# A change to a kernel

A Trainium2 kernel in raw Bass. Each change is traced through the code before it is run; then its result is given, and at the end why.

## The inputs

From the reference program:

~~~python
kernel_name = 'mk_vit_tower_d1_tok_img768_r4_3ce28e'
~~~

The reference program's inputs, by name, type and shape:

~~~text
x: float32 [64, 3, 64, 64]
L0_tok_gamma: float32 [3840]
L0_tok_beta: float32 [3840]
L0_tok_W: float32 [3840, 192]
L0_tok_b: float32 [192]
L0_attn_W_qkv: float32 [192, 576]
L0_attn_b_qkv: float32 [576]
L0_attn_W_proj: float32 [192, 192]
L0_attn_b_proj: float32 [192]
L0_attn_W_gp: float32 [192, 49]
L0_attn_alpha: float32 []
L0_ffn_v_w: float32 [192]
L0_ffn_v_b: float32 []
L0_ffn_gate_w: float32 [192, 8]
L0_ffn_gate_b: float32 [8]
L0_ffn_w1: float32 [8, 192, 768]
L0_ffn_b1: float32 [8, 768]
L0_ffn_w2: float32 [8, 768, 192]
L0_ffn_b2: float32 [8, 192]
L0_ffn_out_w: float32 [2, 192]
L0_ffn_out_b: float32 [192]
L0_ffn_bk_scale: float32 [192]
~~~

## The kernel

This version passes the check below. Parts that the changes do not touch are left out, as marked.

~~~python
from contextlib import ExitStack
import concourse.bass as bass
from concourse import mybir
F32 = mybir.dt.float32
F32R = mybir.dt.float32r
BF16 = mybir.dt.bfloat16
I32 = mybir.dt.int32
U32 = mybir.dt.uint32
ACT = mybir.ActivationFunctionType
ALU = mybir.AluOpType
AX = mybir.AxisListType
P = 128
IMAGES, PLACES, D = 64, 16, 192
TOKENS = IMAGES * PLACES
TILES = TOKENS // P
HALF = TILES // 2
SPLIT = 2
HT = HALF * P
LO = 128
HI = D - LO
SHIFTS = 5
FEATURES = 3840
CHUNKS = 8
# ... lines 24 to 28 left out
EDGE = 96
CROWS = [P] * INNER + [EDGE] * 2
GROUPS = 49
VG = D + GROUPS
VGE = VG + VG % 2
E, F = 8, 768
FC = F // P
FH = F // 2
TOP = 2
BLOCKS = (TOP * TOKENS - E) // P + E
EVEN = BLOCKS + BLOCKS % 2
# ... lines 40 to 46 stand in the diff
C_EXP = 512
C_THR = C_EXP + E
C_RESET = C_THR + E
C_BLK = C_RESET + E * TILES
C_BLK128 = C_BLK + BCOLS
C_TILE = C_BLK128 + BCOLS
C_PART = C_TILE + TOP * TILES
C_OFF = C_PART + 1
C_ALL = C_OFF + P
def tower(nc, pixels, mult_w, edge_w, gammas_betas, tok_b, wqkv, wpg, b_proj, alpha, gate, w1, bias1, w2, b2, spec_w, bk,
          consts, out):
    hn2_rows = nc.dram_tensor("hn2_rows", (TOKENS, D), F32, kind="Internal").ap()
    with ExitStack() as ctx:
        def sb(name, shape, dt=F32):
            return ctx.enter_context(nc.sbuf_tensor(name, shape, dt))
        def sem(name):
            return ctx.enter_context(nc.semaphore(name))
        bank = [ctx.enter_context(nc.psum_tensor(f"bank{i}", [P, 512], F32)) for i in range(5, 8)]
        psT = ctx.enter_context(nc.psum_tensor("psT", [P, 4, 512], F32))
        psE = ctx.enter_context(nc.psum_tensor("psE", [P, 512], F32))
        b0, b1, b2k, b3 = (psT[:, i, :] for i in range(4))
# ... lines 68 to 74 stand in the diff
            tah, tal, tbb, tbh = (lent.enter_context(nc.sbuf_tensor(n, [P, TOKENS], F32R))
# ... lines 76 to 91 stand in the diff
        sqsum = part[1]
        We = part[2].rearrange("p (a n) -> p a n", a=2)[0:EDGE]
        weff = part[3].rearrange("p (a n) -> p a n", a=CHUNKS)
        bacc = part[4]
        one = part[5]
        gb = sb("gb", [P, (2 * SHIFTS + 1) * CHUNKS])
        gam, bet = (gb[:, i * CHUNKS * SHIFTS:(i + 1) * CHUNKS * SHIFTS].rearrange("p (c s) -> p c s", c=CHUNKS)
                    for i in range(2))
        mult = gb[:, 2 * CHUNKS * SHIFTS:]
        tokb = sb("tokb", [P, D])
        g_sb = sb("g_sb", [P, D])
        bw_sb = sb("bw_sb", [P, D])
        st = sb("st", [P, 12, TILES])
        takes = [4 * TILES * P, TILES * D, TILES * D, TILES * GROUPS, TOKENS, 3 * D]
        attn = sb("attn", [P, max(sum(takes), E * FC * D)])
        spot = [attn[:, sum(takes[:i]):sum(takes[:i + 1])] for i in range(len(takes))]
        w2s = attn[:, 0:E * FC * D].rearrange("p (a n) -> p a n", n=D)
        h = spot[1].rearrange("p (t d) -> p t d", t=TILES)
        hb = sb("hb", [P, TILES, D])
        hn = sb("hn", [P, TILES, D])
        ttmp = hn
        bn6 = sb("bn6", [P, TILES, 6])
        mv = sb("mv", [P, TILES, 2])
        rstd = sb("rstd", [P, TILES])
        var = sb("var", [P, TILES])
        sd = sb("sd", [P, TILES])
        warm = sb("warm", [P, 1])
# ... lines 119 to 124 stand in the diff
        wpb = sb("wpb", [HI, VG])
        wvTa = sb("wvTa", [P, D + 1])
        wvTb = sb("wvTb", [HI, D + 1])
        wga = sb("wga", [P, VG])
        wgb = sb("wgb", [HI + 1, VG])
        bpr = sb("bpr", [P, D])
        qk = sb("qk", [P, 4, TOKENS])
        q0, k0, q1, k1 = qk[:, 0], qk[:, 1], qk[0:HI, 2], qk[0:HI, 3]
        hg = qk[:, 0, 0:F]
        hT = qk[:, 1, 0:F].rearrange("p (c n) -> p c n", n=P)
# ... lines 135 to 161 left out
        before = sb("before", [P, E * TILES])
# ... lines 163 to 202 left out
        xah = sb("xah", [P, P], F32R)
        xan = sb("xan", [P, P], F32R)
        xal = sb("xal", [P, P], F32R)
        xbb = sb("xbb", [P, P], F32R)
        xbh = sb("xbh", [P, P], F32R)
# ... lines 208 to 214 left out
        half = [slice(0, HALF), slice(HALF, TILES)]
        cols = [slice(0, HT), slice(HT, TOKENS)]
        names = """s_cst s_gb s_tokb s_qkv s_wp s_bpr s_alpha s_gate s_sw d_b1 d_bias s_w2 s_bk v_weff a_sq
            v_chain v_one v_acc t_sum v_h p_hb pe_hT a_hT pe_qk a_q v_qk pe_vg a_vp a_gelu v_gsub
# ... lines 219 to 222 left out
            p_pass v_sq p_done d_lo p_b1 v_xl t_col p_clear a_q1 p_q1 a_g1 p_g1 a_t v_t v_cw
            p_cw pe_wtab v_wslot d_base p_tabr v_gid v_gwm a_vps a_g a_hi v_blk a_tabr a_top v_top a_hn
            v_nmr v_hnb v_var a_sd v_off pe_sc p_lo p_grow""".split()
        S = {n: sem(n) for n in names}
        d_x = [sem(f"d_x{c}") for c in range(CHUNKS)]
        d_wa = [sem(f"d_wa{i}") for i in range(PAIRS)]
        d_wb = [sem(f"d_wb{i}") for i in range(PAIRS)]
        d_w = [sem(f"d_w{c}") for c in range(CHUNKS)]
        block = ctx.enter_context(nc.Block())
        @block.sync
        def _(sp):
            sp.dma_start(gb[:, :], gammas_betas).then_inc(S["s_gb"], 16)
            for c in ORDER:
                k = CROWS[c]
                if c < INNER:
                    sp.dma_start(Wt[:, c, :, :], mult_w[c]).then_inc(d_w[c], 16)
                else:
                    sp.dma_start(We[:, c - INNER, :], edge_w[c - INNER]).then_inc(d_w[c], 16)
                sp.dma_start(X[0:k, c, :], pixels[c, 0:k, :]).then_inc(d_x[c], 16)
            sp.dma_start(cst[:, :], consts).then_inc(S["s_cst"], 16)
            sp.dma_start(tokb[:, :], tok_b.partition_broadcast(P)).then_inc(S["s_tokb"], 16)
            sp.dma_start(wqa[:, :], wqkv[0:LO]).then_inc(S["s_qkv"], 16)
            sp.dma_start(wqb[:, :], wqkv[LO:]).then_inc(S["s_qkv"], 16)
            sp.dma_start(wpa[:, :], wpg[0:LO]).then_inc(S["s_wp"], 16)
            sp.dma_start(wpb[:, :], wpg[LO:]).then_inc(S["s_wp"], 16)
            sp.dma_start(bpr[:, :], b_proj.partition_broadcast(P)).then_inc(S["s_bpr"], 16)
            sp.dma_start(sig[:, 0:1], alpha.partition_broadcast(P)).then_inc(S["s_alpha"], 16)
            sp.dma_start(wgate[:, :], gate[0:LO]).then_inc(S["s_gate"], 16)
            sp.dma_start(wgateb[:, :], gate[LO:]).then_inc(S["s_gate"], 16)
            sp.dma_start(last_w[0:E, :], b2).then_inc(S["s_sw"], 16)
# ... lines 253 to 271 stand in the diff
                sp.dma_start(w2s[:, e * FC:(e + 1) * FC, :],
                             w2[e].rearrange("(p c) d -> p c d", c=FC)).then_inc(S["s_w2"], 16)
            sp.wait_ge(S["p_ones"], 4)
            sp.wait_ge(S["v_feat"], 1)
            for r in range(2):
                sp.dma_start(rows_last[E + r:E + r + 1, :].rearrange("r (b n) -> r b n", n=PLACES),
                             z[:, r, :]).then_inc(S["d_feat"], 16)
            for f in range(2):
                sp.wait_ge(S["v_out"], 2 * f + 2)
                sp.dma_start(out[f * HT:(f + 1) * HT].rearrange("(t p) d -> p t d", p=P),
                             hb[:, half[f], :]).then_inc(S["d_base"], 16)
            sp.wait_ge(S["d_base"], 32)
        @block.gpsimd
        def _(pool):
            pool.memset(hnTb[HI:HI + 1, :], 1.0).then_inc(S["p_ones"], 1)
            pool.wait_ge(S["p_ones"], 1)
            pool.memset(xbh[HI:P, :].bitcast(F32), 1.0).then_inc(S["p_ones"], 1)
            pool.wait_ge(S["p_ones"], 2)
            pool.memset(scales[:, :], 1.0).then_inc(S["p_ones"], 1)
            pool.wait_ge(S["p_ones"], 3)
            pool.memset(tbh[HI:P, :].bitcast(F32), 1.0).then_inc(S["p_clear"], 1)
# ... lines 293 to 303 stand in the diff
                pool.wait_ge(S[done], 1)
                pool.tensor_tensor(bl[0:HI], src_b[0:HI], bb[0:HI].bitcast(F32), ALU.subtract).then_inc(S[done], 1)
                pool.wait_ge(S[done], 2)
                pool.tensor_tensor(bl[96:97], src_b[HI:HI + 1], bl[HI:HI + 1].bitcast(F32),
# ... lines 308 to 324 stand in the diff
            for f in range(2):
                pool.tensor_tensor(hb[:, half[f], :], h[:, half[f], :],
# ... lines 327 to 341 stand in the diff
            def grown(ins):
                done[0] += 1
                ins.then_inc(S["p_grow"], 1)
                pool.wait_ge(S["p_grow"], done[0])
            def grow_chain(start, stop):
                for n in range(start, stop):
                    w = n + 1
                    pool.tensor_tensor(step[:, w:], grow[:, n, w:], grow[:, n + 1, w:], ALU.add)
                    grown(pool.tensor_scalar(grow[:, n + 2, w:], grow[:, n + 1, w - 1:WIDE - 1], slope[:, n:n + 1],
                                             None, ALU.mult))
# ... lines 352 to 366 left out
            inner = pool.value_load(nblk[0:1, 1:2], min_val=TOP * TOKENS // P // 2 - 5, max_val=EVEN // 2 - 5)
            last_row = pool.to_reg(TOKENS - 1)
            def gather_rows(rows, index, landed):
                pool.indirect_dma_start(rows[:, :], None, hn2_rows,
                                        bass.IndirectOffsetOnAxis(index, 0)).then_inc(landed, 16)
            def gather(b, parity, index, copied):
# ... lines 373 to 377 left out
                gather_rows(xg[parity], index, S[f"d_xg{parity}"])
            def scatter(b, index, rows, earlier):
# ... lines 380 to 384 left out
                pool.indirect_dma_start(out, bass.IndirectOffsetOnAxis(index, 0), rows[:, :], None,
# ... lines 386 to 394 left out
            pool.tensor_tensor(cwr[:, 0, :], weight, cwb[:, 0, :], ALU.subtract).then_inc(S["p_cw"], 1)
# ... lines 396 to 398 left out
            pool.tensor_tensor(cwr[:, 1, :], cwr[:, 0, :], cwb[:, 1, :], ALU.subtract).then_inc(S["p_cw"], 1)
# ... lines 400 to 427 left out
        def _(act):
            for i, c in enumerate(ORDER):
                act.wait_ge(d_x[c], 16)
                if i >= 2:
                    act.wait_ge(S["v_sq"], i)
                k = CROWS[c]
                act.activation(Xsq[0:k, i % 2, :], X[0:k, c, :], ACT.Square).then_inc(S["a_sq"], 1)
            def high_parts(src_a, src_b, ah, bb, bl, done):
                act.activation(ah, src_a, ACT.Copy).then_inc(S[done], 1)
                act.activation(bb[0:HI], src_b[0:HI], ACT.Copy).then_inc(S[done], 1)
# ... lines 438 to 444 stand in the diff
            act.wait_ge(S["t_col"], 1)
            act.activation(g_sb[:, :], b5[:, 0:D], ACT.Copy).then_inc(S["a_g"], 1)
            def deviation(f, turn):
                act.wait_ge(S["v_var"], turn)
                act.activation(sd[:, half[f]], var[:, half[f]], ACT.Sqrt).then_inc(S["a_sd"], 1)
            def norm_rows(src, f):
# ... lines 451 to 464 stand in the diff
            def mixed_weights():
                act.wait_ge(S["pe_wg"], 1)
# ... lines 467 to 472 stand in the diff
                act.activation(tah[:, cols[f]], bank_a, ACT.Copy).then_inc(S["a_t"], 1)
                act.wait_ge(S["pe_hT"], 2 * f + 2)
# ... lines 475 to 491 stand in the diff
                act.activation(vp[:, half[f], :].rearrange("p (a b) g -> p a b g", b=2), vg[:, :, :, 0:D],
                               ACT.Copy).then_inc(S["a_vp"], 1)
            def take_q(f):
                act.wait_ge(S["pe_qk"], 3 * f + 1)
                act.activation(q0[:, cols[f]], b0, ACT.Copy).then_inc(S["a_q"], 1)
            def take_k(f):
                act.wait_ge(S["pe_qk"], 3 * f + 2)
                act.activation(k0[:, cols[f]], b1, ACT.Copy).then_inc(S["a_q"], 1)
            def group_gelu(f):
                act.wait_ge(S["pe_vg"], f + 1)
                act.activation(gw[:, half[f], :].rearrange("p (a b) g -> p a b g", b=2), vg[:, :, :, D:VG],
# ... lines 503 to 506 left out
            def take_groups(f):
                act.wait_ge(S["pe_gwT"], f + 1)
                act.activation(gwT[:, cols[f]], (b0, b1)[f][0:GROUPS, :], ACT.Copy).then_inc(S["a_gwT"], 1)
            def share_values(f):
                act.wait_ge(S["a_vp"], f + 1)
                act.activation(vps[:, half[f], :], vp[:, half[f], :], ACT.Copy,
                               scale=sig[:, 3:4]).then_inc(S["a_vps"], 1)
# ... lines 514 to 516 left out
            def take_weights(f):
                act.wait_ge(S["pe_AT"], f + 1)
                act.activation(AT[:, half[f], :].rearrange("p t n -> p (t n)"), (b0, b1)[f],
                               ACT.Copy).then_inc(S["a_AT"], 1)
# ... lines 521 to 524 left out
            take_values(0)
            take_q(1)
            act.wait_ge(S["s_alpha"], 16)
            act.activation(sig[:, 1:2], sig[:, 0:1], ACT.Exp, scale=-1.0).then_inc(S["a_sig"], 1)
            group_exp(0)
            take_k(1)
            group_gelu(1)
            take_values(1)
            take_groups(0)
            group_exp(1)
            act.wait_ge(S["v_sig"], 1)
# ... lines 536 to 554 stand in the diff
                norm_rows(hb, f)
                act.wait_ge(S["v_hnb"], f + 3)
                act.wait_ge(S["a_hn"], (f + 3) * (HALF - SPLIT))
# ... lines 558 to 568 stand in the diff
            for d in range(2):
                act.dma_start(v2[d * IMAGES:(d + 1) * IMAGES, :],
                              vT[:, :].rearrange("t (b n) -> t b n", n=PLACES)).then_inc(S["d_v"], 16)
            act.wait_ge(S["v_lsub"], 1)
            act.activation(pr[:, :, :], lg[:, :, :], ACT.Exp).then_inc(S["a_lexp"], 1)
            act.wait_ge(S["v_top"], 1)
            act.activation(best[:, :, :], best[:, :, :], ACT.Exp).then_inc(S["a_top"], 1)
            act.wait_ge(S["v_blk"], 1)
            act.activation(tabr[:, :, 0, :], ohblk[:, :, :], ACT.Copy,
                           scale=cst[:, C_PART:C_PART + 1]).then_inc(S["a_tabr"], 1)
            act.wait_ge(S["p_ones"], 4)
            for f in range(2):
                act.wait_ge(S["pe_combT"], f + 1)
                act.activation(rows_last[0:E, cols[f]], (b5, b6)[f][0:E, :], ACT.Copy).then_inc(S["a_combT"], 1)
            act.wait_ge(S["v_emap"], 1)
            n = act.value_load(nblk[0:1, 0:1], min_val=TOP * TOKENS // P, max_val=EVEN)
            def high_x(b):
                act.activation(xan[:, :], b7[:, 0:P], ACT.Copy, scale=-1.0).then_inc(S["a_xh"], 1)
                act.activation(xbb[0:HI, :], b7[0:HI, P:2 * P], ACT.Copy, scale=-1.0).then_inc(S["a_xh"], 1)
                act.wait_ge(S["a_xh"], b * 4 + 2)
                act.activation(xah[:, :], xan[:, :].bitcast(F32), ACT.Copy, scale=-1.0).then_inc(S["a_xh"], 1)
                act.activation(xbh[0:HI, :], xbb[0:HI, :].bitcast(F32), ACT.Copy, scale=-1.0).then_inc(S["a_xh"], 1)
            def gelu(part):
                rows = slice(part * FH // FC, (part + 1) * FH // FC)
                act.activation(hg.rearrange("p (c n) -> p c n", c=FC)[:, :, rows],
                               (b0, b1)[part][:, 0:FH].rearrange("p (n c) -> p c n", c=FC),
# ... lines 595 to 613 left out
        def _(dve):
# ... lines 615 to 624 left out
            def effective(c, i, done):
                dst = weff[:, c, 0:D]
                if i == 0:
                    ins = dve.tensor_scalar(dst, Wt[:, c, 0, :], gam[:, c, 0:1], None, ALU.mult)
                else:
                    dve.wait_ge(S["v_weff"], done)
                    ins = dve.scalar_tensor_tensor(dst, Wt[:, c, i, :], gam[:, c, i:i + 1], dst, ALU.mult, ALU.add)
                ins.then_inc(S["v_weff"], 1)
            def shifted(rows, k, c, i, done):
                dve.wait_ge(S["v_acc"], done)
                dve.scalar_tensor_tensor(bacc[0:k], rows, bet[0:k, c, i:i + 1], bacc[0:k], ALU.mult,
# ... lines 636 to 643 left out
            made = added = 0
            for n, c in enumerate(ORDER):
                dve.wait_ge(d_w[c], 16)
                if c < INNER:
                    for i in range(SHIFTS):
                        effective(c, i, made)
                        made += 1
# ... lines 651 to 653 left out
                else:
                    dve.tensor_scalar(weff[0:EDGE, c, 0:D], We[:, c - INNER, :], gam[0:EDGE, c, 0:1], None,
                                      ALU.mult).then_inc(S["v_weff"], 1)
                    made += 1
# ... lines 658 to 661 left out
            sum_squares(CHUNKS - 1)
# ... lines 663 to 667 left out
            dve.wait_ge(S["t_sum"], 1)
# ... lines 669 to 673 left out
            link(dve.scalar_tensor_tensor(st[:, 2, :], b4[:, 0:TILES], 1.0 / FEATURES, st[:, 1, :],
                                          ALU.mult, ALU.subtract))
# ... lines 676 to 680 left out
            dve.wait_ge(S["a_g"], 1)
            link(dve.tensor_tensor(bw_sb[:, :], b6[:, 0:D], tokb[:, :], ALU.add))
            def make_h(f):
                for t in range(f * HALF, (f + 1) * HALF):
                    ins = dve.scalar_tensor_tensor(ttmp[:, t, :], g_sb[:, :], st[:, 4, t:t + 1], bw_sb[:, :],
                                                   ALU.mult, ALU.add)
                link(ins)
                for t in range(f * HALF, (f + 1) * HALF):
                    ins = dve.scalar_tensor_tensor(h[:, t, :], tv[t][:, 0:D], st[:, 3, t:t + 1], ttmp[:, t, :],
                                                   ALU.mult, ALU.add)
# ... lines 691 to 696 stand in the diff
                for t in range(f * HALF, (f + 1) * HALF):
                    ins = dve.bn_stats(bn6[:, t, :], src[:, t, :])
                link(ins)
                for t in range(f * HALF, (f + 1) * HALF):
                    ins = dve.bn_aggr(mv[:, t, :], bn6[:, t, :])
                link(ins)
                dve.tensor_scalar(var[:, half[f]], mv[:, half[f], 1], EPS, None, ALU.add).then_inc(S["v_var"], 1)
                if between:
                    between()
                dve.wait_ge(S["a_sd"], turn)
# ... lines 707 to 710 left out
                for t in range(f * HALF, f * HALF + SPLIT):
                    ins = dve.tensor_scalar(hn[:, t, :], src[:, t, :], mv[:, t, 0:1], rstd[:, t:t + 1],
                                            ALU.subtract, ALU.mult)
                ins.then_inc(S["v_hnb"], 1)
            def low_rows(f, bank_a):
                dve.wait_ge(S["a_t"], 3 * f + 2)
                dve.tensor_tensor(tal[:, cols[f]], bank_a, tah[:, cols[f]].bitcast(F32), ALU.subtract)
                dve.tensor_tensor(tbb[HI:P, cols[f]], b6[0:HI, :], tbb[0:HI, cols[f]].bitcast(F32),
                                  ALU.subtract).then_inc(S["v_t"], 1)
# ... lines 720 to 722 left out
            low_rows(0, b7)
# ... lines 724 to 728 left out
            def groups_less_max(f):
# ... lines 730 to 732 left out
                dve.tensor_tensor(g, g, gred[:, 0, half[f]].unsqueeze(2).broadcast_to([P, HALF, GROUPS]),
                                  ALU.subtract).then_inc(S["v_gsub"], 1)
# ... lines 735 to 759 left out
            def masked_scores(f):
                dve.wait_ge(S["pe_sc"], f + 1)
                link(dve.scalar_tensor_tensor(tt[:, half[f], :], (b7, b4)[f].rearrange("p (t n) -> p t n", n=P), SCALE,
                                              gwm[:, half[f], :], ALU.mult, ALU.mult))
            def less_max(f):
# ... lines 765 to 768 left out
                dve.tensor_tensor(c, c, cred[:, 0, half[f]].unsqueeze(2).broadcast_to([P, HALF, PLACES]),
                                  ALU.subtract).then_inc(S["v_csub"], 1)
# ... lines 771 to 799 left out
            take_low_rows(1, b1)
# ... lines 801 to 816 left out
            dve.tensor_tensor(lg[:, :, :].rearrange("p (f t) e -> p f t e", f=2), gv[:, :, :, 0:E],
                              by(m8[:, :, 0]).unsqueeze(3).broadcast_to([P, 2, HALF, E]),
                              ALU.subtract).then_inc(S["v_lsub"], 1)
            dve.tensor_tensor(best[:, :, :], m8[:, :, 0:TOP].rearrange("p t j -> p j t"),
                              m8[:, :, 0].unsqueeze(1).broadcast_to([P, TOP, TILES]),
                              ALU.subtract).then_inc(S["v_top"], 1)
# ... lines 823 to 829 left out
            dve.tensor_tensor(fl(rank[:, :, :]), fl(incl[:, :, :]), tot, ALU.subtract)
# ... lines 831 to 835 left out
            link(dve.tensor_tensor(blk[:, 2, :], blk[:, 1, :], blk[:, 0, :], ALU.subtract))
# ... lines 837 to 869 left out
            dve.tensor_scalar(gid[:, :], gidr[:, :], TOKENS - 1, None, ALU.bitwise_and).then_inc(S["v_gid"], 1)
# ... lines 871 to 913 left out
            def low_x(b):
                dve.wait_ge(S["a_xh"], b * 4 + 2)
                dve.scalar_tensor_tensor(xal[:, :], b7[:, 0:P], -1.0, xan[:, :].bitcast(F32), ALU.mult, ALU.subtract)
                dve.scalar_tensor_tensor(xbb[HI:P, :], b7[0:HI, P:2 * P], -1.0, xbb[0:HI, :].bitcast(F32), ALU.mult,
                                         ALU.subtract).then_inc(S["v_xl"], 1)
            def take_h(b):
                for part in range(2):
                    dve.wait_ge(S["pe_hgT"], b * 2 + part + 1)
                    dve.tensor_copy(hT[:, 3 * part:3 * part + 3, :].rearrange("p c n -> p (c n)"),
                                    (b2k, b3)[part][:, 0:FH]).then_inc(S["v_hgT"], 1)
# ... lines 924 to 927 left out
            def take_y(b, parity, earlier):
                dve.wait_ge(S["d_scatter"], earlier)
                dve.tensor_copy(cur[:, 2 + parity:3 + parity], sid[:, bass.ds(b, 1)])
                dve.wait_ge(S["pe_y"], b + 1)
                dve.tensor_scalar(ysb[parity][:, :], b4[:, 0:D], wslot[:, 1, bass.ds(b, 1)], None,
                                  ALU.mult).then_inc(S["v_y"], 1)
            def next_rows(b, parity):
                dve.tensor_copy(cur[:, parity:parity + 1], gid[:, bass.ds(b, 1)]).then_inc(S["v_gidx"], 1)
# ... lines 936 to 944 left out
            middle = dve.value_load(nblk[0:1, 3:4], min_val=TOP * TOKENS // P // 2 - 4, max_val=EVEN // 2 - 4)
# ... lines 946 to 972 left out
        def _(pe):
            tview = psT[:, :, :].rearrange("p a (b n) -> p a b n", b=2)
            def tok(t):
                return slice(t * P, (t + 1) * P)
            def idle_work(bank, times):
                for _ in range(times):
                    pe.matmul(bank.rearrange("p (a n) -> p a n", n=P), offb[:, :],
                              offb[:, :].unsqueeze(1).broadcast_to([P, 4, P]), start=True, stop=True)
            pe.wait_ge(S["v_one"], 1)
            for i in range(WARM):
                pe.matmul(b7[:, 0:P], one, one, start=True, stop=True)
            made = 0
            for i, c in enumerate(ORDER):
                k = CROWS[c]
                made += SHIFTS if c < INNER else 1
                pe.wait_ge(S["v_weff"], made)
                mm = pe.matmul(b5[:, 0:D], one[0:k], weff[0:k, c, 0:D], start=(i == 0), stop=(i == CHUNKS - 1))
                if i == CHUNKS - 1:
# ... lines 991 to 995 left out
                for t in range(TILES):
                    pe.matmul(tview[:, t // 2, t % 2, 0:D + 1], X[0:k, c, tok(t)], weff[0:k, c, :],
                              start=(i == 0 and t % 2 == 0), stop=(i == CHUNKS - 1), skip_group_check=True)
            pe.wait_ge(S["v_acc"], 2 + INNER * ON_DVE)
            pe.matmul(b6[:, 0:D], one, bacc[:, :], start=False, stop=True, skip_group_check=True)
            pe.wait_ge(S["v_sq"], CHUNKS + 1)
            for t in range(TILES):
                mm = pe.matmul(b4[:, t:t + 1], sqsum[:, tok(t)], one[:, 0:1], start=True, stop=True)
            mm.then_inc(S["t_sum"], 1)
# ... lines 1005 to 1008 left out
            idle_work(b7, 3)
            pe.wait_ge(S["v_var"], 1)
            pe.transpose(b4[:, 0:LO], wqa[:, V:V + LO], ident)
            pe.transpose(b4[:, LO:D + 1], wqb[:, V:V + LO], ident[0:HI + 1, 0:HI + 1])
            pe.transpose(b4[0:HI, 256:256 + LO], wqa[:, V + LO:V + D], ident)
            pe.transpose(b4[0:HI, 256 + LO:256 + D + 1], wqb[:, V + LO:V + D],
                         ident[0:HI + 1, 0:HI + 1]).then_inc(S["pe_wvT"], 1)
            idle_work(b7, 2)
            pe.wait_ge(S["a_wvT"], 2)
            pe.wait_ge(S["s_wp"], 32)
            pe.matmul(b4[:, 0:VG], wvTa[:, 0:LO], wpa[:, :], start=True, stop=False)
            pe.matmul(b4[:, 0:VG], wvTb[:, 0:LO], wpb[:, :], start=False, stop=True)
            pe.matmul(b4[0:HI + 1, 256:256 + VG], wvTa[:, LO:D + 1], wpa[:, :], start=True, stop=False,
                      skip_group_check=True)
            pe.matmul(b4[0:HI + 1, 256:256 + VG], wvTb[:, LO:D + 1], wpb[:, :], start=False, stop=True,
                      skip_group_check=True).then_inc(S["pe_wg"], 1)
            pe.wait_ge(S["p_ones"], 2)
            def turn_rows(f, n, low, turned):
                pe.wait_ge(S["v_hnb"], n)
                pe.wait_ge(S["a_hn"], n * (HALF - SPLIT))
                for t in range(HALF):
                    mm = pe.transpose((b7, b4)[f][:, tok(t)], hn[:, f * HALF + t, 0:LO], ident)
                mm.then_inc(S[turned], 1)
# ... lines 1032 to 1038 stand in the diff
            for f in range(2):
                for i, dst in enumerate((b0, b1, b5)):
                    part = slice(i * LO, (i + 1) * LO)
                    if f > 0:
                        if i < 2:
                            pe.wait_ge(S["a_q"], i + 1)
                        else:
                            pe.wait_ge(S["v_qk"], f)
                    pe.wait_ge(S["p_q1"], 3)
                    pe.wait_ge(S["a_t"], 3 * f + 1)
                    pe.matmul(dst, qah[:, part], tah[:, cols[f]], start=True, stop=False)
                    pe.matmul(dst, qal[:, part], tah[:, cols[f]], start=False, stop=False)
                    pe.wait_ge(S["a_t"], 3 * f + 3)
                    pe.matmul(dst, qbl[0:97, part], tbh[0:97, cols[f]], start=False, stop=False)
                    pe.wait_ge(S["v_t"], f + 1)
                    pe.matmul(dst, qah[:, part], tal[:, cols[f]], start=False, stop=False)
                    pe.matmul(dst, qbb[:, part], tbb[:, cols[f]], start=False, stop=True).then_inc(S["pe_qk"], 1)
# ... lines 1056 to 1062 left out
                for t in range(HALF):
                    dst = vg[:, t // 2, t % 2, 0:VGE]
                    T = f * HALF + t
                    pe.matmul(dst, tah[:, tok(T)], gah[:, :], start=True, stop=False)
                    pe.matmul(dst, tah[:, tok(T)], gal[:, :], start=False, stop=False)
                    pe.matmul(dst, tal[:, tok(T)], gah[:, :], start=False, stop=False)
                    pe.matmul(dst, tbb[:, tok(T)], gbb[:, :], start=False, stop=False)
                    mm = pe.matmul(dst, tbh[0:97, tok(T)], gbl[0:97, :], start=False, stop=True)
                mm.then_inc(S["pe_vg"], 1)
            def turn_groups(f):
                pe.wait_ge(S["v_gw"], f + 1)
                pe.wait_ge(S["a_q"], f + 3)
                for t in range(HALF):
                    mm = pe.transpose((b0, b1)[f][0:GROUPS, tok(t)], gw[:, f * HALF + t, :], ident)
                mm.then_inc(S["pe_gwT"], 1)
            def scores(f, tiles):
                pe.wait_ge(S["a_q"], 2 * f + 2)
                pe.wait_ge(S["v_qk"], f + 1)
                for t in tiles:
                    T = f * HALF + t
                    dst = (b7, b4)[f][:, tok(t)]
                    pe.matmul(dst, q0[:, tok(T)], k0[:, tok(T)], start=True, stop=False)
                    mm = pe.matmul(dst, q1[:, tok(T)], k1[:, tok(T)], start=False, stop=True)
                return mm
            def group_products(f):
                pe.wait_ge(S["a_gwT"], f + 1)
                for t in range(HALF):
                    T = f * HALF + t
# ... lines 1091 to 1094 left out
            def turn_weights(f):
                pe.wait_ge(S["v_A"], f + 1)
                for t in range(HALF):
                    mm = pe.transpose((b0, b1)[f][:, tok(t)], Aw[:, f * HALF + t, :], ident)
# ... lines 1099 to 1107 left out
                pe.wait_ge(S["a_AT"], f + 1)
                for T in range(f * HALF, (f + 1) * HALF):
                    mm = pe.matmul(attended(T), AT[:, T, :], vp[:, T, :], start=False, stop=True,
                                   skip_group_check=True)
                mm.then_inc(S["pe_o"], 1)
            for f in range(2):
                turn_groups(f)
                scores(f, range(2))
                group_products(f)
                scores(f, range(2, HALF)).then_inc(S["pe_sc"], 1)
            turn_weights(0)
# ... lines 1119 to 1124 stand in the diff
            def gate_logits(tiles):
                for T in tiles:
                    t, dst = T % HALF, gate_ps[T // HALF]
                    pe.matmul(dst[:, t * 16:t * 16 + E + 1], hnTa[:, tok(T)], wgate[:, :], start=True, stop=False)
# ... lines 1129 to 1135 stand in the diff
            pe.wait_ge(S["v_hT"], 1)
            gate_logits(range(3))
            turn_rows(1, 4, b1, "pe_h2T")
            gate_logits(range(3, HALF)).then_inc(S["pe_gate"], 1)
            pe.wait_ge(S["a_hT"], 2)
            pe.wait_ge(S["v_hT"], 2)
            gate_logits(range(HALF, TILES)).then_inc(S["pe_gate"], 1)
            pe.wait_ge(S["v_v"], 1)
            pe.transpose(b4[0:TILES, 0:P], vcl[:, :], ident).then_inc(S["pe_vT"], 1)
            idle_work(b1, 7)
            pe.wait_ge(S["v_M"], 1)
# ... lines 1147 to 1150 left out
            idle_work(b1, 10)
            pe.wait_ge(S["a_tabr"], 1)
            pe.wait_ge(S["p_tabr"], 1)
            JT = TOP * TILES
            for r in range(JT):
                pe.wait_ge(S["v_tabr"], r + 1)
                mm = pe.matmul(b2k[:, 0:2 * BCOLS], ohoff[:, r, :], tabr[:, r, :, :].rearrange("p a b -> p (a b)"),
                               start=(r == 0), stop=(r == JT - 1))
            mm.then_inc(S["pe_tab"], 1)
            idle_work(b1, 8)
            pe.wait_ge(S["v_comb"], 1)
            for f in range(2):
                for t in range(HALF):
# ... lines 1164 to 1171 stand in the diff
            def expert(b):
                return pe.value_load(emap[0:1, bass.ds(b, 1)], min_val=0, max_val=E - 1)
            first = expert(0)
            last_expert = pe.alloc_register("last_expert")
            pe.reg_mov(last_expert, first)
            def turn_x(rows):
                pe.transpose(b7[:, 0:P], rows[:, 0:LO], ident)
                pe.transpose(b7[0:HI, P:2 * P], rows[:, LO:D], ident).then_inc(S["pe_xT"], 1)
# ... lines 1180 to 1194 stand in the diff
                    mm = pe.transpose((b2k, b3)[part][:, (c % 3) * P:(c % 3 + 1) * P], hg[:, c * P:(c + 1) * P],
                                      ident)
                    if c % 3 == 2:
                        mm.then_inc(S["pe_hgT"], 1)
            def down(e):
                for c in range(FC):
                    mm = pe.matmul(b4[:, 0:D], hT[:, c, :], w2s[:, bass.ds(e * FC + c, 1), :], start=(c == 0),
                                   stop=(c == FC - 1))
                mm.then_inc(S["pe_y"], 1)
            pe.wait_ge(S["d_xg0"], 16)
# ... lines 1205 to 1242 left out
            half_n = pe.value_load(nblk[0:1, 2:3], min_val=TOP * TOKENS // P // 2, max_val=EVEN // 2)
# ... lines 1244 to 1282 left out
def times_read():
    import numpy as np
    c = np.zeros((P, CHUNKS), np.float32)
# ... lines 1286 to 1291 left out
def lay_pixels(x):
# ... lines 1293 to 1295 left out
    a = np.zeros((CHUNKS, P, TOKENS), x.dtype)
    a[:INNER] = x.reshape(64, 3, 4, 16, 4, 16).transpose(3, 5, 1, 0, 2, 4).reshape(INNER, P, TOKENS)
    inner = padded[:, :, 1:65, 1:65]
    rows = lambda z: z.reshape(64, 3, 4, 16, 4).transpose(3, 1, 0, 2, 4).reshape(48, TOKENS)
    colm = lambda z: z.reshape(64, 3, 4, 4, 16).transpose(4, 1, 0, 2, 3).reshape(48, TOKENS)
    left = rows(padded[:, :, 1:65, 0:64:16])
    right = rows(padded[:, :, 1:65, 17:66:16])
# ... lines 1303 to 1320 left out
def kernel(**inputs):
# ... lines 1322 to 1327 left out
    def vec(v):
        a, b = lay_rows(v)
        full = _np.zeros((CHUNKS, P, SHIFTS), v.dtype)
# ... lines 1331 to 1334 left out
    qkv = _np.concatenate([qkv[:, 0:LO], qkv[:, D:D + LO], qkv[:, LO:D], qkv[:, D + LO:]], 1)
# ... lines 1336 to 1339 left out
    laid = {
# ... lines 1341 to 1344 left out
        "b_proj": g["L0_attn_b_proj"], "alpha": g["L0_attn_alpha"].reshape(1), "gate": gate, "w1": g["L0_ffn_w1"],
        "bias1": g["L0_ffn_b1"].reshape(BR, E * F // BR),
# ... lines 1347 to 1354 left out
    args.append(nc.dram_tensor("out_0_dram", (TOKENS, D), _mybir.dt.float32, kind="ExternalOutput").ap())
# ... lines 1356 to 1358 left out
~~~

## The check

Each version is built for the chip and then run in the instruction-level simulator with its race detector on. The run must end, and the outputs must be finite and agree with the reference within bounds. A version can fail by a data race, a semaphore race, a deadlock, NaN or inf, wrong values, a read of memory that it has not written, or a refusal by the build. The simulator fills memory that was never written with NaN and refuses most reads of bytes that still belong to an earlier tile.

## Change 1, to the kernel above

~~~diff
--- before.py
+++ after.py
@@ -40,7 +40,12 @@
 BCOLS = EVEN + 2
 FAR = 2 * TOP * TOKENS
 PAIRS = E // 2
-BR = 96
+BR = E
+AH, AL, BH, BL = range(4)
+HIGHS = ((6, AL), (7, AL), (6, BL), (7, BL), (0, AL), (1, AL), (0, BL), (1, BL),
+         (2, AL), (3, AL), (2, BL), (3, BL), (4, BL), (5, BL), (4, AL), (5, AL))
+THIN_POOL = (6, 7, 0, 1)
+LOW_DMAS = 6
 EPS = 1e-5
 SCALE = float(D) ** -0.5
 C_ID, C_DIAG, C_TRI, C_ONE = 0, 128, 256, 384
@@ -68,7 +73,7 @@
         b4 = psE[:, :]
         b5, b6, b7 = (t[:, :] for t in bank)
         cst = sb("cst", [P, C_ALL])
-        sizes = [2 * TOKENS, TOKENS, 2 * D, CHUNKS * (D + 1), D, P, 900]
+        sizes = [2 * TOKENS, TOKENS, 2 * D, CHUNKS * (D + 1), D, P, 840]
         with ExitStack() as lent:
             X = lent.enter_context(nc.sbuf_tensor("X", [P, CHUNKS, TOKENS], F32))
             early = lent.enter_context(nc.sbuf_tensor("early", [P, sum(sizes)], F32))
@@ -76,16 +81,12 @@
                                   for n in ("tah", "tal", "tbb", "tbh"))
             qah, qal, qbb, qbl = (lent.enter_context(nc.sbuf_tensor(n, [P, 2 * D], F32R))
                                   for n in ("qah", "qal", "qbb", "qbl"))
+        with ExitStack() as lent:
             gah, gal, gbb, gbl = (lent.enter_context(nc.sbuf_tensor(n, [P, VGE], F32R))
                                   for n in ("gah", "gal", "gbb", "gbl"))
         shared = sb("shared", [P, TOP * TILES * (P // 2 + BCOLS + 3 * BCOLS // 2)])
-        w1ah = sb("w1ah", [P, E, F], F32R)
-        w1al = sb("w1al", [P, E, F])
-        w1bh = sb("w1bh", [P, E, F], F32R)
-        w1bl = sb("w1bl", [P, E, F])
-        b1r = sb("b1r", [BR, E * F // BR])
-        b1h = sb("b1h", [BR, E * F // BR], F32R)
-        b1l = sb("b1l", [BR, E * F // BR], F32R)
+        w1p = sb("w1p", [P, E, 4, F])
+        w1r = w1p.bitcast(F32R)
         starts = [sum(sizes[:i]) for i in range(len(sizes) + 1)]
         part = [early[:, starts[i]:starts[i + 1]] for i in range(len(sizes))]
         Xsq = part[0].rearrange("p (a n) -> p a n", a=2)
@@ -119,6 +120,9 @@
         nmr = sb("nmr", [P, TILES])
         hnTa = sb("hnTa", [P, TOKENS])
         hnTb = sb("hnTb", [HI + 1, TOKENS])
+        b1r = hnTa[0:BR, 0:F]
+        b1h = hnTb[0:BR, 0:F].bitcast(F32R)
+        b1l = hnTa[32:32 + BR, 0:F].bitcast(F32R)
         wqa = spot[5]
         wqb = sb("wqb", [HI + 1, 3 * D])
         wpa = sb("wpa", [P, VG])
@@ -253,19 +257,19 @@
             sp.dma_start(last_w[E:E + 3, :], spec_w).then_inc(S["s_sw"], 16)
             sp.wait_ge(S["p_ones"], 3)
             sp.dma_start(scales[E:E + 3, :], bk.partition_broadcast(3)).then_inc(S["s_bk"], 16)
-            sp.dma_start(b1r[:, :], bias1).then_inc(S["d_b1"], 16)
-            def thin_weights(g):
+            sp.dma_start(b1r, bias1).then_inc(S["d_b1"], 16)
+            def first_weights(g):
+                pair = slice(2 * g, 2 * g + 2)
+                sp.dma_start(w1p[:, pair, AL, :], w1[pair, 0:LO, :].rearrange("e p f -> p e f")).then_inc(d_wa[g], 16)
                 for i in range(2):
-                    sp.dma_start(w1bl[i * HI:(i + 1) * HI, 2 * g:2 * g + 2, :],
-                                 w1[2 * g:2 * g + 2, LO:D, :].rearrange("e p f -> p e f")).then_inc(d_wb[g], 16)
-            for g in range(1, PAIRS):
-                thin_weights(g)
+                    sp.dma_start(w1p[i * HI:(i + 1) * HI, pair, BL, :],
+                                 w1[pair, LO:D, :].rearrange("e p f -> p e f")).then_inc(d_wb[g], 16)
+            first_weights(3)
             sp.wait_ge(S["t_sum"], 1)
-            for g in range(PAIRS):
-                sp.dma_start(w1al[:, 2 * g:2 * g + 2, :],
-                             w1[2 * g:2 * g + 2, 0:LO, :].rearrange("e p f -> p e f")).then_inc(d_wa[g], 16)
+            first_weights(0)
+            first_weights(1)
             sp.wait_ge(S["pe_vg"], 2)
-            thin_weights(0)
+            first_weights(2)
             sp.wait_ge(S["pe_o"], 2)
             sp.wait_ge(S["p_hb"], 2)
             for e in range(E):
@@ -293,11 +297,6 @@
             pool.wait_ge(S["p_clear"], 1)
             pool.memset(qbl[HI:P, :].bitcast(F32), 0.0).then_inc(S["p_clear"], 1)
             pool.wait_ge(S["p_clear"], 2)
-            pool.memset(gbl[HI:P, :].bitcast(F32), 0.0).then_inc(S["p_clear"], 1)
-            pool.wait_ge(S["p_clear"], 3)
-            for i, g in enumerate((gah, gal, gbb, gbl)):
-                pool.memset(g[:, VG:VGE].bitcast(F32), 0.0).then_inc(S["p_clear"], 1)
-                pool.wait_ge(S["p_clear"], 4 + i)
             def low_parts(src_a, src_b, ah, al, bb, bl, high, done):
                 pool.wait_ge(S[high], 4)
                 pool.tensor_tensor(al, src_a, ah.bitcast(F32), ALU.subtract).then_inc(S[done], 1)
@@ -308,17 +307,24 @@
                                    ALU.subtract).then_inc(S[done], 1)
                 pool.wait_ge(S[done], 3)
             low_parts(wqa[:, 0:2 * D], wqb[:, 0:2 * D], qah[:, :], qal[:, :], qbb[:, :], qbl[:, :], "a_q1", "p_q1")
-            def low_of_pair(rows, minus_high, made):
-                pool.wait_ge(S["a_hi"], made)
-                pool.dma_start(rows, minus_high.bitcast(F32), accum_op=ALU.add).then_inc(S["d_lo"], 16)
+            def low_of_pair(g, low, rows):
+                pool.wait_ge(S["a_hi"], HIGHS.index((2 * g + 1, low)) + 1)
+                pool.dma_start(w1p[0:rows, 2 * g:2 * g + 2, low, :], w1p[0:rows, 2 * g:2 * g + 2, low - 1, :],
+                               accum_op=ALU.add).then_inc(S["d_lo"], 16)
             pool.wait_ge(S["d_b1"], 16)
-            pool.tensor_copy(b1h[:, :], b1r[:, :]).then_inc(S["p_b1"], 1)
+            pool.tensor_copy(b1h, b1r).then_inc(S["p_b1"], 1)
             pool.wait_ge(S["p_b1"], 1)
-            pool.tensor_tensor(b1l[:, :], b1r[:, :], b1h[:, :].bitcast(F32), ALU.subtract).then_inc(S["p_b1"], 1)
+            pool.tensor_tensor(b1l, b1r, b1h.bitcast(F32), ALU.subtract).then_inc(S["p_b1"], 1)
             pool.wait_ge(S["p_b1"], 2)
-            low_of_pair(w1al[:, 0:2, :], w1ah[:, 0:2, :], 2)
+            pool.wait_ge(S["t_sum"], 1)
+            pool.memset(gbl[HI:P, :].bitcast(F32), 0.0).then_inc(S["p_clear"], 1)
+            pool.wait_ge(S["p_clear"], 3)
+            for i, g in enumerate((gah, gal, gbb, gbl)):
+                pool.memset(g[:, VG:VGE].bitcast(F32), 0.0).then_inc(S["p_clear"], 1)
+                pool.wait_ge(S["p_clear"], 4 + i)
+            low_of_pair(3, AL, P)
+            low_of_pair(0, AL, P)
             low_parts(wga[:, :], wgb[:, :], gah[:, 0:VG], gal[:, 0:VG], gbb[:, 0:VG], gbl[:, 0:VG], "a_g1", "p_g1")
-            low_of_pair(w1al[:, 2:4, :], w1ah[:, 2:4, :], 4)
             pool.wait_ge(S["s_bpr"], 16)
             pool.wait_ge(S["v_h"], 2)
             pool.wait_ge(S["v_hnb"], 2)
@@ -327,15 +333,18 @@
                                    bpr[:, :].unsqueeze(1).broadcast_to([P, HALF, D]),
                                    ALU.add).then_inc(S["p_hb"], 1)
             pool.wait_ge(S["p_hb"], 2)
-            for g in range(2, PAIRS):
-                low_of_pair(w1al[:, 2 * g:2 * g + 2, :], w1ah[:, 2 * g:2 * g + 2, :], 2 * g + 2)
-            for i, e in enumerate((2, 3, 4, 5, 6, 7, 0, 1)):
-                pool.wait_ge(S["a_hi"], E + i + 1)
-                pool.tensor_tensor(w1bl[0:HI, e, :], w1bl[0:HI, e, :], w1bh[0:HI, e, :].bitcast(F32),
+            for e in THIN_POOL:
+                pool.wait_ge(S["a_hi"], HIGHS.index((e, BL)) + 1)
+                pool.tensor_tensor(w1p[0:HI, e, BL, :], w1p[0:HI, e, BL, :], w1p[0:HI, e, BH, :],
                                    ALU.add).then_inc(S["p_lo"], 1)
+            pool.wait_ge(d_wb[2], 32)
+            pool.wait_ge(S["p_lo"], len(THIN_POOL))
+            low_of_pair(1, AL, P)
+            low_of_pair(1, BL, HI)
+            low_of_pair(2, BL, HI)
             for i, b in enumerate((b1h, b1l)):
-                pool.dma_start(w1bl[HI + i:HI + i + 1].rearrange("o e f -> o (e f)").rearrange(
-                    "o (p n) -> o p n", p=BR), b[:, :].bitcast(F32)).then_inc(S["d_bias"], 16)
+                pool.dma_start(w1p[HI + i:HI + i + 1, :, BL, :], b.bitcast(F32)).then_inc(S["d_bias"], 16)
+            low_of_pair(2, AL, P)
             pool.wait_ge(S["pe_o"], 2)
             pool.memset(rows_last, 1.0).then_inc(S["p_ones"], 1)
             done = [0]
@@ -438,7 +447,7 @@
                 act.activation(bb[HI:P], src_b[0:HI], ACT.Copy).then_inc(S[done], 1)
                 act.activation(bl[HI:HI + 1], src_b[HI:HI + 1], ACT.Copy).then_inc(S[done], 1)
             act.wait_ge(S["s_qkv"], 32)
-            act.wait_ge(S["p_clear"], 3)
+            act.wait_ge(S["p_clear"], 2)
             high_parts(wqa[:, 0:2 * D], wqb[:, 0:2 * D], qah[:, :], qbb[:, :], qbl[:, :], "a_q1")
             act.wait_ge(S["v_var"], 1)
             act.activation(st[:, 6, :], st[:, 5, :], ACT.Sqrt).then_inc(S["a_sd"], 1)
@@ -451,14 +460,14 @@
                 for t in range(f * HALF + SPLIT, (f + 1) * HALF):
                     act.activation(hn[:, t, :], src[:, t, :], ACT.Identity, bias=nmr[:, t:t + 1],
                                    scale=rstd[:, t:t + 1]).then_inc(S["a_hn"], 1)
-            def high_w1(c):
-                e = c % E
-                if c < E:
-                    act.wait_ge(d_wa[e // 2], 16)
-                    act.activation(w1ah[:, e, :], w1al[:, e, :], ACT.Copy, scale=-1.0).then_inc(S["a_hi"], 1)
-                else:
-                    act.wait_ge(d_wb[e // 2], 32)
-                    act.activation(w1bh[:, e, :], w1bl[:, e, :], ACT.Copy, scale=-1.0).then_inc(S["a_hi"], 1)
+            def high_w1(start, stop):
+                for e, low in HIGHS[start:stop]:
+                    if low == AL:
+                        act.wait_ge(d_wa[e // 2], 16)
+                    else:
+                        act.wait_ge(d_wb[e // 2], 32)
+                    act.activation(w1r[:, e, low - 1, :], w1p[:, e, low, :], ACT.Copy, scale=-1.0
+                                   ).then_inc(S["a_hi"], 1)
             act.wait_ge(S["pe_wvT"], 1)
             act.activation(wvTa[:, :], b4[:, 0:D + 1], ACT.Copy).then_inc(S["a_wvT"], 1)
             act.activation(wvTb[:, :], b4[0:HI, 256:256 + D + 1], ACT.Copy).then_inc(S["a_wvT"], 1)
@@ -467,6 +476,7 @@
                 act.activation(wga[:, :], b4[:, 0:VG], ACT.Copy).then_inc(S["a_wg"], 1)
                 act.activation(wgb[:, :], b4[0:HI + 1, 256:256 + VG], ACT.Copy).then_inc(S["a_wg"], 1)
                 act.wait_ge(S["a_wg"], 2)
+                act.wait_ge(S["p_clear"], 3)
                 high_parts(wga[:, :], wgb[:, :], gah[:, 0:VG], gbb[:, 0:VG], gbl[:, 0:VG], "a_g1")
             def high_rows(f, bank_a):
                 act.wait_ge(S["pe_hT"], 2 * f + 1)
@@ -475,17 +485,16 @@
                 act.activation(tbb[0:HI, cols[f]], b6[0:HI, :], ACT.Copy).then_inc(S["a_t"], 1)
                 act.wait_ge(S["a_t"], 3 * f + 2)
                 act.activation(tbh[0:HI, cols[f]], tbb[0:HI, cols[f]].bitcast(F32), ACT.Copy).then_inc(S["a_t"], 1)
-            high_w1(0)
-            high_w1(1)
+            high_w1(0, 5)
             for f in range(2):
                 deviation(f, f + 2)
                 act.wait_ge(S["v_nmr"], f + 1)
                 norm_rows(h, f)
                 if f == 0:
+                    high_w1(5, 6)
                     high_rows(0, b7)
                     mixed_weights()
-                    high_w1(2)
-                    high_w1(3)
+                    high_w1(6, 8)
             act.wait_ge(S["v_h"], 2)
             act.wait_ge(S["t_sum"], 1)
             def take_values(f):
@@ -536,19 +545,17 @@
             act.wait_ge(S["p_hb"], 2)
             share_values(0)
             share_values(1)
-            high_w1(4)
+            high_w1(8, 9)
             take_groups(1)
-            high_w1(5)
+            high_w1(9, 10)
             score_exp(0)
-            high_w1(6)
-            high_w1(7)
+            high_w1(10, 12)
             take_weights(0)
-            high_w1(10)
-            high_w1(11)
+            high_w1(12, 14)
             score_exp(1)
             act.activation(warm[:, :], cst[:, C_ONE:C_ONE + 1], ACT.Sqrt)
             take_weights(1)
-            high_w1(12)
+            high_w1(14, 15)
             for f in range(2):
                 deviation(f, f + 4)
                 act.wait_ge(S["v_nmr"], f + 3)
@@ -558,11 +565,10 @@
                 act.dma_start(hn2_rows[f * HT:(f + 1) * HT].rearrange("(t p) d -> p t d", p=P),
                               hn[:, half[f], :]).then_inc(S["d_hn2"], 16)
                 if f == 0:
-                    high_w1(13)
+                    high_w1(15, 16)
+                    act.wait_ge(S["d_bias"], 32)
                 act.wait_ge(S["pe_h2T"], 2 * f + 1)
                 act.activation(hnTa[:, cols[f]], (b7, b4)[f], ACT.Copy).then_inc(S["a_hT"], 1)
-            for c in (14, 15, E, E + 1):
-                high_w1(c)
             act.wait_ge(S["pe_vT"], 1)
             act.activation(vT[:, :], b4[0:TILES, 0:P], ACT.Copy).then_inc(S["a_vT"], 1)
             act.wait_ge(S["a_vT"], 1)
@@ -691,6 +697,7 @@
                 ins.then_inc(S["v_h"], 1)
                 dve.wait_ge(S["v_h"], f + 1)
             def take_low_rows(f, bank):
+                dve.wait_ge(S["d_bias"], 32)
                 dve.wait_ge(S["pe_h2T"], 2 * f + 2)
                 dve.tensor_copy(hnTb[0:HI, cols[f]], bank[0:HI, :]).then_inc(S["v_hT"], 1)
             def norm(src, f, turn, between=None):
@@ -1032,7 +1039,7 @@
                 for t in range(HALF):
                     mm = pe.transpose(low[0:HI, tok(t)], hn[:, f * HALF + t, LO:D], ident)
                 mm.then_inc(S[turned], 1)
-            idle_work(b7, 13)
+            idle_work(b7, 8)
             turn_rows(0, 1, b6, "pe_hT")
             pe.wait_ge(S["a_g"], 1)
             idle_work(b5, 2)
@@ -1119,6 +1126,7 @@
             shared_values(0)
             scored_values(0)
             shared_values(1)
+            idle_work(b7, 4)
             turn_weights(1)
             scored_values(1)
             pe.wait_ge(S["s_gate"], 32)
@@ -1129,7 +1137,7 @@
                     mm = pe.matmul(dst[:, t * 16:t * 16 + E + 1], hnTb[:, tok(T)], wgateb[:, :], start=False,
                                    stop=True)
                 return mm
-            idle_work(b1, 4)
+            idle_work(b1, 7)
             turn_rows(0, 3, b0, "pe_h2T")
             idle_work(b1, 5)
             pe.wait_ge(S["a_hT"], 1)
@@ -1164,8 +1172,8 @@
                     mm = pe.transpose((b5, b6)[f][0:E, tok(t)], comb[:, f * HALF + t, :], ident)
                 mm.then_inc(S["pe_combT"], 1)
             idle_work(b1, 4)
-            pe.wait_ge(S["d_lo"], 16 * PAIRS)
-            pe.wait_ge(S["p_lo"], E)
+            pe.wait_ge(S["d_lo"], 16 * LOW_DMAS)
+            pe.wait_ge(S["p_lo"], len(THIN_POOL))
             pe.wait_ge(S["d_bias"], 32)
             pe.wait_ge(S["v_emap"], 1)
             n = pe.value_load(nblk[0:1, 0:1], min_val=TOP * TOKENS // P, max_val=EVEN)
@@ -1180,15 +1188,15 @@
             def up(part, e, b):
                 dst = (b0, b1)[part][:, 0:FH]
                 fs = slice(part * FH, (part + 1) * FH)
-                pe.matmul(dst, xan[:, :], w1ah[:, bass.ds(e, 1), fs], start=True, stop=False)
-                pe.matmul(dst, xah[:, :], w1al.bitcast(F32R)[:, bass.ds(e, 1), fs], start=False, stop=False)
-                pe.matmul(dst, xbh[0:HI + 2, :], w1bl.bitcast(F32R)[0:HI + 2, bass.ds(e, 1), fs], start=False,
-                          stop=False)
+                def piece(i, rows=P):
+                    return w1r[0:rows, bass.ds(e, 1), i, fs]
+                pe.matmul(dst, xan[:, :], piece(AH), start=True, stop=False)
+                pe.matmul(dst, xah[:, :], piece(AL), start=False, stop=False)
+                pe.matmul(dst, xbh[0:HI + 2, :], piece(BL, HI + 2), start=False, stop=False)
                 if part == 0:
                     pe.wait_ge(S["v_xl"], b + 1)
-                pe.matmul(dst, xal[:, :], w1ah[:, bass.ds(e, 1), fs], start=False, stop=False)
-                pe.matmul(dst, xbb[:, :], w1bh[:, bass.ds(e, 1), fs], start=False,
-                          stop=True).then_inc(S[f"pe_up{part}"], 1)
+                pe.matmul(dst, xal[:, :], piece(AH), start=False, stop=False)
+                pe.matmul(dst, xbb[:, :], piece(BH), start=False, stop=True).then_inc(S[f"pe_up{part}"], 1)
             def turn_h():
                 for c in range(FC):
                     part = c // 3
~~~

### Trace

1. Hunks in order.
 - Constants: BR becomes 8; AH, AL, BH, BL, HIGHS, THIN_POOL and LOW_DMAS are new.
 - `sizes` ends in 840 instead of 900.
 - gah, gal, gbb, gbl move to a second `lent`. w1ah, w1al, w1bh, w1bl become `w1p [P, E, 4, F]` with view `w1r`.
 - b1r, b1h, b1l become slices of hnTa and hnTb.
 - SP: `first_weights` in the order 3, (t_sum) 0, 1, (pe_vg) 2.
 - Pool: the g memsets move behind t_sum; low_of_pair is reordered, THIN_POOL takes four experts, the bias DMAs get new shapes.
 - ACT: p_clear waits become 2 and 3; high_w1 takes ranges; a wait on d_bias is added.
 - DVE: d_bias wait in take_low_rows.
 - PE: idle_work counts change, `idle_work(b7, 4)` is added, the d_lo and p_lo totals change, `up` reads w1r.

2. Layout in bytes from the base of `lent`. X is 8·1024·4 = 32768. early is (2048+1024+384+1544+192+128+840)·4 = 24640, ending at 57408. tah to tbh add 16384, to 73792; qah to qbl add 6144, to 79936. The second `lent` starts again at 0: four of 968 bytes, about 3.9 KB, over X chunk 0. BLOCKS = 23, EVEN = 24, BCOLS = 26, so shared is 16·(64+26+39)·4 = 8256. w1p starts at 8256 with 12288 per expert: e0 and e1 end at 32832, e2 and e3 at 57408, e4 and e5 at 81984, e6 and e7 at 106560. The old four tensors took the same 98304 and the bias tensors are gone, so space does not grow.

3. Which loads may run early? Pair 3 lies above 79936, so no lent bytes: its load before t_sum is free. Pair 0 covers X, pair 1 covers early, both behind `sp.wait_ge(S["t_sum"], 1)`. PE's last X, weff, bacc, `one` and sqsum matmuls precede t_sum in program order, and PE matmuls complete in order. ACT's squares are behind `pe.wait_ge(S["v_sq"], CHUNKS + 1)`. Pair 2 covers tah and qah and sits behind pe_vg 2; the qk matmuls of f = 1 precede its vg matmuls. Does anyone use part[6]? The printed lines name parts 0 to 5 only; the rest is left out.

4. gah over X chunk 0: the first writer is `pool.memset(gbl[HI:P, :]...)` after `pool.wait_ge(S["t_sum"], 1)`. ACT writes gah only after `act.wait_ge(S["p_clear"], 3)`, which that memset raises. p_clear runs tbh 1, qbl 2, gbl 3, columns 4 to 7; for the q parts ACT needs qbl only, and 2 is right. Columns VG:VGE are disjoint from ACT's 0:VG, and the pool passes p_clear 7 before low_parts for g. shared now lies over gah: its printed writer, tabr in ACT, comes after v_blk, in the routing and long after pe_vg 2. The other writers of shared are left out.

5. HIGHS against the calls: (0,5), (5,6), (6,8), (8,9), (9,10), (10,12), (12,14), (14,15), (15,16) cover 16 entries once each. First trip: (6,AL) waits d_wa[3] 16 and writes w1r[:, 6, 0]. Middle: index 8, (2,AL), waits d_wa[1]. Last: (5,AL) waits d_wa[2] and writes piece 0 of e5. low-1 is AH for AL and BH for BL.

6. low_of_pair waits: (3,AL) on a_hi 2; (0,AL) on 6; (1,AL) on 10; (1,BL) on 12; (2,BL) on 14; (2,AL) on 16. In each pair the even expert comes earlier in HIGHS. Six DMAs give 96 = 16·LOW_DMAS. The thin pool ops wait 3, 4, 7, 8 for experts 6, 7, 0, 1. So BL is lowered for 6, 7, 0, 1 by pool and 2, 3, 4, 5 by DMA, and AL for all four pairs. None is done twice. d_lo is waited on only at its full total, so in-flight DMAs sharing it cannot satisfy it early.

7. Can the cross waits lock? Pool reaches the g memsets after a_q1 4, which ACT gives needing p_clear 2 only. a_hi 6 comes from `high_w1(5, 6)`, before mixed_weights; a_g1 then needs p_clear 3, which pool raised earlier. p_hb follows v_hnb 2. ACT's wait for p_hb 2 stands before entry 8, and nothing pool needs before p_hb (a_hi 6, a_g1, v_h 2 and v_hnb 2 among it) hangs on that wait. After that pool needs 8, 10, 12, 14 and then starts the bias DMAs. ACT reaches entry 13 before score_exp(1), and waits for d_bias only in the second norm, after entry 15. a_hi 16 is therefore already raised. The take_low_rows calls follow pe_h2T 2, likewise late. No cycle.

8. Bias staging. SP writes hnTa[0:8, 0:768] from bias1 (8, 768). Pool copies to hnTb[0:8] as F32R, then subtracts into hnTa[32:40]. Pool moving from partition 0 to 32 is a move across quadrants; the start, 32, is a quadrant start, and the quadrant hold rule in the Trainium skill is one for Vector instructions. The second op reads b1h after `pool.wait_ge(S["p_b1"], 1)`. hnTb row 64's ones lie outside rows 0 to 7.

9. Are hnTa and hnTb overwritten too soon? ACT writes hnTa cols 0:512 after `act.wait_ge(S["d_bias"], 32)`, and f = 1 follows in order. DVE has the same wait in take_low_rows. Both DMAs make 32, so their reads are over.

10. Bias destination: `w1p[HI + i:HI + i + 1, :, BL, :]` is [1, 8, 768] against a source [8, 768]; the old pair was [1, 96, 64] against [96, 64], the same form. Order: bias row r is expert r, matching reshape(8, 768). Rows 64 and 65 of BL are read by ACT for BH; the last such read is entry 13, and pool has passed a_hi 14 in low_of_pair(2, BL). The lowering DMAs for BL cover rows 0:64 only, so the bytes are disjoint.

11. PE operands: AH and BH have all 128 rows, since BL is loaded to both halves. BL rows 0:66 are low parts and bias. AL has 128 rows. Each product pairs as before: xan with AH, xah with AL, xbh with BL, xal with AH, xbb with BH. a_hi 16 reaches PE through d_lo 96. The `bass.ds(e, 1), i, fs` shape is [rows, 1, 384], as before.

12. `idle_work(b7, 4)` before turn_weights(1): does it destroy live scores or meet DVE on the bank? b7 holds scores of f = 0, read by masked_scores(0). turn_weights(0) waits v_A 1, which is made from that result, and PE passed it earlier. Later, turn_rows(0, 3) starts b7 afresh. Where attended(T) lives is left out; eight tiles of 192 need four banks, and b2k, b3, b5, b6 would suffice, but this is not shown. The other idle_work hunks only change counts at places that already exist.

13. Weighing: no printed line yields a fault. The riskiest new access is the bias staging inside hnTa and hnTb, closed by the two d_bias waits; next comes gah over X, closed by the pool's t_sum wait. What remains open is unseen: the bank of attended against the new b7 work, early users of shared, and part[6]. The forecast is a pass.

Verdict before the run: it passes the check (chance of passing: 77 in 100).

### Result

The version passed the check. It also gave the right result on a Trainium2 chip.

## Why change 1 passed

A near version failed with a data race:

~~~text
RaceCondition: Single-core race (core 0)
READ(w1p) without proper synchronization with prior op WRITE(w1p) that updates d_bias to 16, but this READ only waited on d_bias >= 0. The prior op is SDMA packets on SWDGE queue 0 (qPoolDynamic) engines 0,1,2,3,4,5,6,7,8,9,10,11,12,13,14,15 (#4 on engine 0).
Prior Instruction I-183 :  PL DMACopy out=[dt.float32@w1p_set+1575168:[[24576, 1], [3072, 8], [1, 768]]] in=[dt.float32@hnTb_set:[[1024, 8], [1, 1], [1, 768]]] queue=qPoolDynamic mode=Copy oob_is_err=True cce_op=AluOpType.bypass single_packet=False ant_dge_precooked=False  update:S[d_bias]+=16
[cut]
~~~

From that version to this one:

~~~diff
--- before.py
+++ after.py
@@ -44,5 +44,5 @@
 AH, AL, BH, BL = range(4)
 HIGHS = ((6, AL), (7, AL), (6, BL), (7, BL), (0, AL), (1, AL), (0, BL), (1, BL),
-         (2, AL), (3, AL), (2, BL), (3, BL), (4, AL), (5, AL), (4, BL), (5, BL))
+         (2, AL), (3, AL), (2, BL), (3, BL), (4, BL), (5, BL), (4, AL), (5, AL))
 THIN_POOL = (6, 7, 0, 1)
 LOW_DMAS = 6
@@ -340,11 +340,10 @@
             pool.wait_ge(d_wb[2], 32)
             pool.wait_ge(S["p_lo"], len(THIN_POOL))
-            for g in range(1, 3):
-                low_of_pair(g, AL, P)
-                low_of_pair(g, BL, HI)
-                if g == 1:
-                    for i, b in enumerate((b1h, b1l)):
-                        pool.dma_start(w1p[HI + i:HI + i + 1, :, BL, :], b.bitcast(F32)
-                                       ).then_inc(S["d_bias"], 16)
+            low_of_pair(1, AL, P)
+            low_of_pair(1, BL, HI)
+            low_of_pair(2, BL, HI)
+            for i, b in enumerate((b1h, b1l)):
+                pool.dma_start(w1p[HI + i:HI + i + 1, :, BL, :], b.bitcast(F32)).then_inc(S["d_bias"], 16)
+            low_of_pair(2, AL, P)
             pool.wait_ge(S["pe_o"], 2)
             pool.memset(rows_last, 1.0).then_inc(S["p_ones"], 1)
~~~

The easiest place to break is the bias write into `BL` rows 64 and 65. ACT makes each `BH` from all 128 rows of `BL` (`act.activation(w1r[:, e, low - 1, :], w1p[:, e, low, :]`), so those rows must stay as loaded until every `BL` entry of `HIGHS` is done.

Here `(5, BL)` is entry 13, so `low_of_pair(2, BL, HI)` waits for `a_hi` 14 just before the bias DMAs on the same Pool stream. All eight `BL` reads are then finished. ACT waits for `d_bias` only after `high_w1(15, 16)`, so this wait closes no cycle.

The near version issued the bias DMAs after pair 1, at `a_hi` 12, with `(4, BL)` and `(5, BL)` at entries 14 and 15. Its message names I-183, a Pool DMA from `hnTb` (`b1h`) to element 1575168 = 64·24576 + 3·768: row 64, piece `BL`. The unordered READ of `w1p` is cut off; likely it is ACT's read of `BL` for expert 4 or 5. The diff moves those reads before the `a_hi` 14 wait and the DMAs after it.

The rule, from the message with the code: a read by one engine and a DMA write of the same bytes issued by another need a semaphore between them. The near version on a chip: not run.

The trace in hindsight. The forecast was right. Step 10 decided it: "the last such read is entry 13, and pool has passed a_hi 14" is the ordering the near version lacked. Step 13 ranked the staging in `hnTa` and `hnTb` as riskiest instead.

Step 7 is false in "The take_low_rows calls follow pe_h2T 2": `dve.wait_ge(S["d_bias"], 32)` stands before the `pe_h2T` wait in that function.

The recounted sizes, the 16 `HIGHS` entries, the `a_hi` waits, 96 for `d_lo` and `p_clear` 1 to 7 hold. Step 4 (that `tabr` lies in `shared`), step 3 (part[6]) and step 12 (banks of `attended`) rested on left-out lines. The pass shows no simulator fault there, and the chip's right result agrees.

To carry over. When data is packed into spare rows of a buffer whose full height another engine still reads, check that the writer waits for the last of those reads, counting the entries in their actual order.
